# A change to a kernel

A Trainium2 kernel in Tile for eight cores. Each change is traced through the code before it is run; then its result is given, and at the end why.

## The inputs

From the reference program:

~~~python
kernel_name = 'mk_seq_preln_d1_jaxref_r8_99ad74'
_drawn_inputs = setup_float32
def setup_float32(seed: int=0):
    np.random.seed(seed)
    _w = jnp.asarray
    def _L0_attn_setup():
        import jax, jax.numpy as jnp
        import numpy as np
        import math
        HIDDEN = 512
        NUM_HEADS = 32
        HEAD_DIM = HIDDEN // NUM_HEADS
        SCALE = 1.0 / HEAD_DIM
        def _alibi_slopes(n_heads: int) -> np.ndarray:
            cp2 = 2 ** math.floor(math.log2(n_heads))
            base = 2 ** (-2 ** (-(math.log2(cp2) - 3)))
            slopes = base ** np.arange(1, cp2 + 1, dtype=np.float32)
            if cp2 != n_heads:
                extra_base = 2 ** (-2 ** (-(math.log2(2 * cp2) - 3)))
                n_rem = min(cp2, n_heads - cp2)
                extra = extra_base ** np.arange(1, 1 + 2 * n_rem, 2, dtype=np.float32)
                slopes = np.concatenate([slopes, extra])
            return slopes.astype(np.float32)
        key = jax.random.key(0)
        k1, k2, k3, k4, k5 = jax.random.split(key, 5)
        B, S = (2, 256)
        return {'hidden_states': jax.random.normal(k1, (B, S, HIDDEN), dtype=jnp.float32), 'w_attn': jax.random.normal(k2, (HIDDEN, 3 * HIDDEN), dtype=jnp.float32) * 0.02, 'b_attn': jnp.zeros((3 * HIDDEN,), dtype=jnp.float32), 'w_proj': jax.random.normal(k3, (HIDDEN, HIDDEN), dtype=jnp.float32) * 0.02, 'b_proj': jnp.zeros((HIDDEN,), dtype=jnp.float32)}
    _L0_attn_in = _L0_attn_setup()
    def _L0_ffn_setup():
        import jax, jax.numpy as jnp
        import numpy as np
        HIDDEN = 512
        INTER = 1376
        key = jax.random.key(0)
        k0, k1, k2, k3 = jax.random.split(key, 4)
        scale_h = 1.0 / np.sqrt(HIDDEN)
        scale_i = 1.0 / np.sqrt(INTER)
        return {'x': jax.random.normal(k0, (4, 32, HIDDEN), dtype=jnp.float32), 'w_gate': jax.random.normal(k1, (INTER, HIDDEN), dtype=jnp.float32) * scale_h, 'w_up': jax.random.normal(k2, (INTER, HIDDEN), dtype=jnp.float32) * scale_h, 'w_down': jax.random.normal(k3, (HIDDEN, INTER), dtype=jnp.float32) * scale_i}
    _L0_ffn_in = _L0_ffn_setup()
    _d = {'L0_attn_hidden_states': _L0_attn_in['hidden_states'], 'L0_attn_w_attn': _L0_attn_in['w_attn'], 'L0_attn_b_attn': _L0_attn_in['b_attn'], 'L0_attn_w_proj': _L0_attn_in['w_proj'], 'L0_attn_b_proj': _L0_attn_in['b_proj'], 'L0_ffn_w_gate': _L0_ffn_in['w_gate'], 'L0_ffn_w_up': _L0_ffn_in['w_up'], 'L0_ffn_w_down': _L0_ffn_in['w_down']}
    _x0 = _d['L0_attn_hidden_states']
    _d['L0_attn_hidden_states'] = jax.random.normal(jax.random.fold_in(jax.random.key(0), 1), (4, 512, 512), dtype=_x0.dtype)
    del _x0
    return _d
def setup_float32(seed=0):
    import zlib
    import numpy as np
    out = dict(_drawn_inputs(seed))
    spreads = {'L0_attn_b_attn': (0.0, 0.1), 'L0_attn_b_proj': (0.0, 0.1)}
    factors = {}
    for name, (base, spread) in spreads.items():
        noise = np.random.default_rng([zlib.crc32(name.encode()), seed]).standard_normal(out[name].shape)
        drawn = base * np.exp(spread * noise) if base else spread * noise
        out[name] = jnp.asarray(drawn.astype(out[name].dtype))
    for name, factor in factors.items():
        out[name] = (out[name] * factor).astype(out[name].dtype)
    return out
def setup_inputs():
    return {k: jnp.asarray(v).astype(jnp.bfloat16) for k, v in setup_float32(0).items()}
~~~

## The kernel

This version passes the check below.

~~~python
import numpy as np
import ml_dtypes
import concourse.bass as bass
import concourse.tile as tile
from concourse import mybir
from concourse.kernels.custom_comms.operand import get_peer_info
from concourse.libnrt import PhysicalAddress, logical_to_physical_core_id
F32 = mybir.dt.float32
BF16 = mybir.dt.bfloat16
ACT = mybir.ActivationFunctionType
ALU = mybir.AluOpType
PSUM = bass.MemoryType.PSUM
ENG = mybir.EngineType
S, H, NH, HD, P = 512, 512, 32, 16, 128
NL = 16
NIT = 11
VC = 18
EPS = 1e-5
GROUP = [list(range(8))]
KTS = ((0, 1), (2, 3, 0, 1))
def input_shard_spec():
    batch = ("core_a", "core_b")
    return {
        "L0_attn_hidden_states": (batch, None, None),
        "L0_ffn_w_gate": (None, batch),
        "L0_ffn_w_up": (None, batch),
        "L0_ffn_w_down": (batch, None),
    }
def _decay_table():
    slopes = (2.0 ** (-0.25)) ** np.arange(1, NH + 1, dtype=np.float64)
    p = np.arange(P)
    tab = np.zeros((2, P, 4, NL), dtype=np.float64)
    for par in range(2):
        for d in range(4):
            tab[par, :, d, :] = np.exp(slopes[None, NL * par : NL * par + NL] * (p[:, None] - 64 - 128 * d))
    return tab.astype(np.float32)
def _head_masks():
    m = np.zeros((P, 2), dtype=np.float32)
    for p in range(P):
        m[p, (p // 16) % 2] = 1.0 / 16.0
    return m
def vidx(d, kt):
    return (0, 4, 7, 9)[d] + kt
def peer(arm, rank):
    dst = PhysicalAddress.from_phys(
        logical_to_physical_core_id(arm.logical - arm.logical % 8 + rank, 0), node_id=arm.pa.node_id
    )
    info = get_peer_info(arm.pa, dst)
    return {"pid": info.peer_pid, "routing_id": info.peer_routing_id, "dma_engine_mask": info.peer_dma_mask}
def lanes(arm, rank):
    return bin(peer(arm, rank)["dma_engine_mask"]).count("1")
def kernel(tc, ins, outs):
    nc = tc.nc
    out = outs[0]
    x = ins["L0_attn_hidden_states"]
    w_attn, b_attn = ins["L0_attn_w_attn"], ins["L0_attn_b_attn"]
    w_proj, b_proj = ins["L0_attn_w_proj"], ins["L0_attn_b_proj"]
    w_gate, w_up, w_down = ins["L0_ffn_w_gate"], ins["L0_ffn_w_up"], ins["L0_ffn_w_down"]
    ident_d = nc.inline_tensor(np.eye(P, dtype=np.float32).astype(ml_dtypes.bfloat16), name="identc")
    hm_d = nc.inline_tensor(_head_masks(), name="hmc")
    decay_d = nc.inline_tensor(_decay_table(), name="decayc")
    with (
        tc.tile_pool(name="const", bufs=1) as cp,
        tc.tile_pool(name="work", bufs=2) as wp,
        tc.tile_pool(name="prob", bufs=6) as pp,
        tc.tile_pool(name="psc", bufs=2, space=PSUM) as psc,
        tc.tile_pool(name="psa", bufs=2, space=PSUM) as psa,
        tc.tile_pool(name="psv", bufs=2, space=PSUM) as psv,
    ):
        xt = cp.tile([P, 4, H], BF16, name="xt")
        xv = x[0].rearrange("(t p) h -> t p h", p=P)
        for t in range(4):
            (nc.sync if t % 2 == 0 else nc.scalar).dma_start(out=xt[:, t, :], in_=xv[t])
        ident = cp.tile([P, P], BF16, name="ident")
        nc.scalar.dma_start(out=ident[:], in_=ident_d[:])
        par = nc.sync.snap(nc.sync.partition_id() % 2)
        wq = cp.tile([P, 4, 3, 2 * P], BF16, name="wq")
        wq_v = w_attn.rearrange("(k p) (j two c) -> two p k j c", p=P, j=3, two=2)
        wg_n = cp.tile([P, 6, P], BF16, name="wg_n")
        wu_n = cp.tile([P, 6, P], BF16, name="wu_n")
        wd_n = cp.tile([P, 768], BF16, name="wd_n")
        bqk_b = cp.tile([P, 2, 2], BF16, name="bqk_b")
        bqk_v = b_attn.rearrange("(j two c p) -> two p j c", j=3, two=2, p=P)
        bvr = cp.tile([P, 2 * P], BF16, name="bvr")
        nc.gpsimd.memset(bvr[:], 0.0)
        wtab = cp.tile([P, 4, NL], F32, name="wtab")
        for j in (1, 0):
            nc.sync.dma_start(out=wq[:, :, j, :], in_=wq_v[bass.ds(par, 1), :, :, j, :].squeeze(0))
        with nc.allow_non_contiguous_dma(reason="small bias"):
            for j in range(2):
                nc.sync.dma_start(out=bqk_b[:, j, :], in_=bqk_v[bass.ds(par, 1), :, j, :].squeeze(0))
        nc.sync.dma_start(out=wq[:, :, 2, :], in_=wq_v[bass.ds(par, 1), :, :, 2, :].squeeze(0))
        nc.sync.dma_start(out=bvr[0:1, :], in_=b_attn[bass.ds(2 * H + 256 * par, 256)].unsqueeze(0))
        nc.sync.dma_start(out=wtab[:], in_=decay_d[bass.ds(par, 1)].squeeze(0))
        nc.sync.dma_start(out=wg_n[:], in_=w_gate[bass.ds(par * 608, 768), :].rearrange("(m p) h -> p m h", p=P))
        nc.sync.dma_start(out=wu_n[:], in_=w_up[bass.ds(par * 608, 768), :].rearrange("(m p) h -> p m h", p=P))
        nc.sync.dma_start(out=wd_n[:], in_=w_down[:, bass.ds(par * 608, 768)])
        xres = cp.tile([P, 2, H], BF16, name="xres")
        nc.sync.dma_start(
            out=xres[:], in_=x[0].rearrange("(c two p) h -> two p c h", two=2, p=P)[bass.ds(par, 1)].squeeze(0)
        )
        wpj = cp.tile([P, 4, H], BF16, name="wpj")
        nc.sync.dma_start(out=wpj[:], in_=w_proj.rearrange("(k p) h -> p k h", p=P))
        hm = cp.tile([P, 2], F32, name="hm")
        nc.gpsimd.dma_start(out=hm[:], in_=hm_d[:])
        bpr = cp.tile([P, H], BF16, name="bpr")
        nc.gpsimd.memset(bpr[:], 0.0)
        nc.gpsimd.dma_start(out=bpr[0:1, :], in_=b_proj[:].unsqueeze(0))
        mhalf = cp.tile([P, 2], F32, name="mhalf")
        nc.vector.memset(mhalf[:], -0.5)
        warm = cp.tile([P, 512], BF16, name="warm")
        nc.vector.memset(warm[:], 0.0)
        scr = cp.tile([P, 2], F32, name="scr")
        nc.scalar.activation(out=scr[:], in_=mhalf[:], func=ACT.Exp)
        e0 = cp.tile([P, P], BF16, name="e0")
        nc.vector.memset(e0[:], 0.0)
        nc.vector.memset(e0[0:1, :], 1.0)
        vp = cp.tile([P, 10, NL, VC], BF16, name="vp")
        nc.gpsimd.memset(vp[:, :, :, 17:18], 1.0)
        wall = cp.tile([P, 8, 1536], BF16, name="wall")
        wdn = cp.tile([P, 8, 768], BF16, name="wdn")
        xatt = [cp.tile([P, 2, 2, P], BF16, name=f"xatt{c}") for c in range(2)]
        yall = [cp.tile([P, 8, H], BF16, name="yall0")] + [cp.tile([P, 8, H // 2], BF16, name=f"yall1{h}") for h in range(2)]
        att = [cp.tile([P, 2, 2, P], BF16, name=f"att{c}") for c in range(2)]
        wu = psa.tile([P, 512], F32, name="wu", tag="acc")
        for _ in range(11):
            nc.tensor.matmul(wu[:], lhsT=warm[:, 0:P], rhs=warm[:], start=True, stop=True)
        xnT = cp.tile([P, 4, S], BF16, name="xnT")
        xns = []
        for u in range(2):
            mv = wp.tile([P, 2, 2], F32, name="mv", tag="mva")
            for t in range(2):
                st = wp.tile([P, 6], F32, name="st", tag="sta")
                nc.vector.bn_stats(out=st[:], in_=xt[:, 2 * u + t, :])
                nc.vector.bn_aggr(out=mv[:, t, :], in_=st[:])
            rs = wp.tile([P, 2], F32, name="rs", tag="rsa")
            nc.vector.tensor_scalar_add(out=rs[:], in0=mv[:, :, 1], scalar1=EPS)
            nc.gpsimd.tensor_tensor(out=rs[:], in0=rs[:], in1=mhalf[:], op=ALU.pow)
            xns.append((mv, rs))
        def transpose_x(tt, pool, tag):
            mv, rs = xns[tt // 2]
            t = tt % 2
            xn = wp.tile([P, H], BF16, name="xn", tag="xn")
            nc.vector.tensor_scalar(
                out=xn[:], in0=xt[:, tt, :], scalar1=mv[:, t, 0:1], scalar2=rs[:, t : t + 1],
                op0=ALU.subtract, op1=ALU.mult,
            )
            pt = pool.tile([P, 4, P], BF16, name="pt", tag=tag)
            for k in range(4):
                nc.tensor.transpose(pt[:, k, :], xn[:, k * P : (k + 1) * P], ident[:])
            nc.scalar.copy(out=xnT[:, :, tt * P : (tt + 1) * P], in_=pt[:])
        bqk = cp.tile([P, 2, 2], F32, name="bqk")
        qm = cp.tile([P, 2, 4, 2, P], BF16, name="qm")
        kT = cp.tile([P, 2, S], BF16, name="kT")
        def qk_proj(u, i):
            pq = psa.tile([P, 2, 256], F32, name="pq", tag="acc")
            toks = slice(256 * u, 256 * u + 256)
            for j in (1, 0):
                for k in range(4):
                    nc.tensor.matmul(
                        pq[:, j, :], lhsT=wq[:, k, j, i * P : (i + 1) * P], rhs=xnT[:, k, toks], start=k == 0, stop=k == 3
                    )
            nc.scalar.activation(out=kT[:, i, toks], in_=pq[:, 1, :], func=ACT.Identity, bias=bqk[:, 1, i : i + 1])
            for hh in range(2):
                nc.vector.tensor_scalar(
                    out=qm[:, i, 2 * u : 2 * u + 2, hh, :],
                    in0=pq[:, 0, :].rearrange("p (t q) -> p t q", t=2),
                    scalar1=bqk[:, 0, i : i + 1],
                    scalar2=hm[:, hh : hh + 1],
                    op0=ALU.add,
                    op1=ALU.mult,
                )
        def v_proj(kt):
            pv = psa.tile([P, 2 * P], F32, name="pvp", tag="acc")
            for k in range(4):
                nc.tensor.matmul(
                    pv[:], lhsT=xnT[:, k, kt * P : (kt + 1) * P], rhs=wq[:, k, 2, :], start=k == 0, stop=False
                )
            nc.tensor.matmul(pv[:], lhsT=e0[:], rhs=bvr[:], start=False, stop=True)
            for d in range(4 - kt):
                nc.vector.tensor_tensor(
                    out=vp[:, vidx(d, kt), :, 0:16],
                    in0=pv[:].rearrange("p (h d) -> p h d", h=NL),
                    in1=wtab[:, d, :].unsqueeze(2).to_broadcast([P, NL, 16]),
                    op=ALU.mult,
                )
        mine = cp.tile([P, 1536], BF16, name="mine")
        mined = cp.tile([P, 768], BF16, name="mined")
        def weight_prep(j):
            src = (wg_n, wu_n, wd_n)[j]
            pt = psa.tile([P, 6, P], BF16, name="wt", tag="acc")
            for m in range(6):
                blk = src[:, m, :] if j < 2 else src[:, m * P : (m + 1) * P]
                nc.tensor.transpose(pt[:, m, :], blk, ident[:])
            dst = mine[:, j * 768 : (j + 1) * 768] if j < 2 else mined[:]
            nc.vector.tensor_copy(out=dst, in_=pt[:].rearrange("p m q -> p (m q)"))
        def weight_send(cc, dst, src, sem, local):
            inc = cc.remote_dma_broadcast_einops(
                dst[:], src[:], remote_sem=sem, repeat="R p f -> S p R f", local_sem=local
            )
            cc.wait_inc(sem, inc, acquire=[dst[:]])
        def scores(c, i, kt):
            t0 = max(kt, 2 * c)
            n = 2 * P * (2 * c + 2 - t0)
            pts = []
            sc = [psc.tile([P, 2, 512], F32, name="sc", tag="sc") for _ in range(2)]
            for g in range(4):
                rows = slice(32 * g, 32 * g + 32)
                nc.tensor.matmul(
                    sc[g // 2][:, g % 2, 0:n],
                    lhsT=kT[rows, i, kt * P : (kt + 1) * P],
                    rhs=qm[rows, i, t0 : 2 * c + 2, :, :],
                    start=True,
                    stop=True,
                )
            for u in range(2):
                pt = pp.tile([P, 2, 512], BF16, name="pt", tag="pt")
                nc.scalar.activation(out=pt[:, :, 0:n], in_=sc[u][:, :, 0:n], func=ACT.Exp)
                if kt >= 2 * c:
                    dg = pt[:, :, 0 : 2 * P].rearrange("p r (a q) -> p r a q", q=P)
                    nc.gpsimd.affine_select(
                        out=dg, in_=dg, pattern=[[0, 2], [0, 2], [1, P]], compare_op=ALU.is_ge, fill=0.0,
                        base=0, channel_multiplier=-1,
                    )
                pts.append(pt)
            return pts
        def attend(c, i, kt, pts, pv):
            t0 = max(kt, 2 * c)
            for g in range(4):
                for hh in range(2):
                    h = 2 * g + hh
                    for t in range(t0, 2 * c + 2):
                        o = (t - t0) * 2 * P + hh * P
                        nc.tensor.matmul(
                            pv[:, t - 2 * c, h, :],
                            lhsT=pts[g // 2][:, g % 2, o : o + P],
                            rhs=vp[:, vidx(t - kt, kt), 8 * i + h, :],
                            start=kt == KTS[c][0] and g == 0 and hh == 0 and t == t0,
                            stop=kt == KTS[c][-1] and g == 3 and hh == 1 and t == 2 * c + 1,
                        )
        def normalize(c, i, pv):
            rd = wp.tile([P, 2, 8], F32, name="rd", tag="rd")
            nc.vector.reciprocal(out=rd[:], in_=pv[:, :, :, 16])
            nc.vector.tensor_tensor(
                out=att[c][:, :, i, :].rearrange("p t (h d) -> p t h d", d=HD),
                in0=pv[:, :, :, 0:HD],
                in1=rd[:].unsqueeze(3).to_broadcast([P, 2, 8, HD]),
                op=ALU.mult,
            )
        def exchange(cc, c, parts, sem, local):
            n = 0
            for arm in tc.SwitchCoreId([ENG.Pool], n=128):
                r = arm.logical % 8
                pr = r % 2
                to = peer(arm, r ^ 1)
                n = 0
                for i in parts:
                    cc.remote_dma(xatt[c][:, pr, i, :], att[c][:, 1 - pr, i, :], remote_sem=sem, local_sem=local, **to)
                    n += lanes(arm, r ^ 1)
                for i in parts:
                    nc.gpsimd.tensor_copy(out=xatt[c][:, pr, i, :], in_=att[c][:, pr, i, :])
                cc.wait_inc(
                    local, n, acquire_for_writing=[att[c][:, 1 - pr, i, :] for i in parts], block_collective=True
                )
            cc.wait_inc(sem, n, acquire=[xatt[c][:, h, i, :] for h in range(2) for i in parts])
        def send_out(cc, piece, y, sem, local, rows, cols, queues):
            dst = yall[piece]
            for arm in tc.SwitchCoreId([ENG.Pool] + [q.engine for q in queues], n=128):
                r = arm.logical % 8
                to = peer(arm, 0)
                cc.remote_dma(dst[:, r, :], y[:], remote_sem=sem, local_sem=local, **to)
                cc.wait_inc(local, lanes(arm, 0), acquire_for_writing=[y[:]], block_collective=True)
                if r == 0:
                    tot = 0
                    for s in range(8):
                        pa = PhysicalAddress.from_phys(
                            logical_to_physical_core_id(arm.logical + s, 0), node_id=arm.pa.node_id
                        )
                        tot += bin(get_peer_info(pa, arm.pa).peer_dma_mask).count("1")
                    cc.wait_inc(sem, tot, acquire=[dst[:]])
                    for b in range(4):
                        queues[b % len(queues)].dma_start(
                            out=out[b, rows, cols].rearrange("(two p) h -> p two h", two=2),
                            in_=dst[:, 2 * b : 2 * b + 2, :],
                        )
        def post(cc, c, pool, tag, width):
            po = psa.tile([P, 512], F32, name="po", tag="acc")
            nc.tensor.matmul(po[:], lhsT=ident[:], rhs=xres[:, c, :], start=True, stop=False)
            nc.tensor.matmul(po[:], lhsT=e0[:], rhs=bpr[:], start=False, stop=False)
            pt = psa.tile([P, 4, P], BF16, name="ptp", tag="acc")
            attnT = wp.tile([P, 4, P], BF16, name="attnT", tag="attnT")
            for i in range(2):
                for h in range(2):
                    nc.tensor.transpose(pt[:, 2 * h + i, :], xatt[c][:, h, i, :], ident[:])
            nc.vector.tensor_copy(out=attnT[:], in_=pt[:])
            for k in range(4):
                nc.tensor.matmul(po[:], lhsT=attnT[:, k, :], rhs=wpj[:, k, :], start=False, stop=k == 3)
            yield
            st = wp.tile([P, 6], F32, name="st", tag="stb")
            mv = wp.tile([P, 2], F32, name="mv", tag="mvb")
            rs = wp.tile([P, 1], F32, name="rs", tag="rsb")
            xn = wp.tile([P, H], BF16, name="xn2", tag="xn2")
            nc.vector.bn_stats(out=st[:], in_=po[:])
            nc.vector.bn_aggr(out=mv[:], in_=st[:])
            nc.vector.tensor_scalar_add(out=rs[:], in0=mv[:, 1:2], scalar1=EPS)
            nc.gpsimd.tensor_tensor(out=rs[:], in0=rs[:], in1=mhalf[:, 0:1], op=ALU.pow)
            nc.vector.tensor_scalar(
                out=xn[:], in0=po[:], scalar1=mv[:, 0:1], scalar2=rs[:, 0:1], op0=ALU.subtract, op1=ALU.mult
            )
            x1 = wp.tile([P, H], F32, name="x1", tag="x1")
            nc.vector.tensor_copy(out=x1[:], in_=po[:])
            yield
            pt = psa.tile([P, 4, P], BF16, name="pt2", tag="acc")
            for k in range(4):
                nc.tensor.transpose(pt[:, k, :], xn[:, k * P : (k + 1) * P], ident[:])
            x2T = wp.tile([P, 4, P], BF16, name="x2T", tag="x2T")
            nc.vector.tensor_copy(out=x2T[:], in_=pt[:])
            yield
            hT = wp.tile([P, NIT, P], BF16, name="hT", tag="hT")
            for b0 in range(0, NIT, width):
                nb = min(width, NIT - b0)
                pg = pool.tile([P, 2, width, P], F32, name="pg", tag=tag)
                for j in range(2):
                    for b in range(nb):
                        it = b0 + b
                        half, m = (0, it) if it < 5 else (1, it - 5)
                        for k in range(4):
                            o = j * 768 + m * P
                            nc.tensor.matmul(
                                pg[:, j, b, :],
                                lhsT=wall[:, 2 * k + half, o : o + P],
                                rhs=x2T[:, k, :],
                                start=k == 0,
                                stop=k == 3,
                            )
                    if j == 0:
                        yield
                th = wp.tile([P, 4, P], F32, name="th", tag="th")
                nc.scalar.activation(out=th[:, 0:nb, :], in_=pg[:, 0, 0:nb, :], func=ACT.Tanh, scale=0.5)
                nc.vector.scalar_tensor_tensor(
                    out=th[:, 0:nb, :], in0=th[:, 0:nb, :], scalar=1.0, in1=pg[:, 0, 0:nb, :], op0=ALU.add, op1=ALU.mult
                )
                nc.vector.tensor_tensor(out=hT[:, b0 : b0 + nb, :], in0=th[:, 0:nb, :], in1=pg[:, 1, 0:nb, :], op=ALU.mult)
                yield
            ncol = 1 if c == 0 else 2
            w = H // ncol
            for hcol in range(ncol):
                js = 4 // ncol
                pd = psa.tile([P, js, P], F32, name="pd", tag="acc")
                for it in range(NIT):
                    half, m = (0, it) if it < 5 else (1, it - 5)
                    nc.tensor.matmul(
                        pd[:],
                        lhsT=hT[:, it, :],
                        rhs=wdn[:].rearrange("p (j two) f -> p j two f", two=2)[
                            :, js * hcol : js * hcol + js, half, m * P : m * P + P
                        ],
                        start=it == 0,
                        stop=it == NIT - 1,
                    )
                    if it % 4 == 3 and c == 0:
                        yield
                y = wp.tile([P, w], BF16, name="y", tag=f"y{c}")
                nc.vector.scalar_tensor_tensor(
                    out=y[:], in0=pd[:].rearrange("p j q -> p (j q)"), scalar=0.5, in1=x1[:, hcol * w : hcol * w + w],
                    op0=ALU.mult, op1=ALU.add,
                )
                piece = c + hcol
                send_out(
                    cc, piece, y, cc.sems[5 + piece], cc.sems[13 + piece], slice(2 * c * P, (2 * c + 2) * P),
                    slice(hcol * w, hcol * w + w), [nc.sync, nc.scalar] if piece == 2 else [nc.sync],
                )
        def early(cc):
            transpose_x(2, psa, "acc")
            transpose_x(3, psa, "acc")
            yield
            qk_proj(1, 0)
            yield
            qk_proj(1, 1)
            yield
            v_proj(2)
            v_proj(3)
            yield
            for j in range(3):
                weight_prep(j)
                if j == 1:
                    weight_send(cc, wall, mine, cc.sems[0], cc.sems[8])
                yield
            weight_send(cc, wdn, mined, cc.sems[1], cc.sems[9])
            yield
        def pump(gen, n):
            for _ in range(n):
                if next(gen, "end") == "end":
                    return
        with tc.collective(
            replica_groups=GROUP,
            shared_outs=[wall[:], wdn[:], xatt[0][:], xatt[1][:]] + [t[:] for t in yall],
            sems=16,
        ) as cc:
            nc.gpsimd.tensor_copy(out=bqk[:], in_=bqk_b[:])
            transpose_x(0, psv, "pv")
            transpose_x(1, psv, "pv")
            qk_proj(0, 0)
            qk_proj(0, 1)
            for d in range(4):
                n = 4 - d
                v0 = vidx(d, 0)
                nc.gpsimd.tensor_copy(
                    out=vp[:, v0 : v0 + n, :, 16:17],
                    in_=wtab[:, d, :].unsqueeze(1).unsqueeze(3).to_broadcast([P, n, NL, 1]),
                )
            units = [(c, i, kt) for c in range(2) for i in range(2) for kt in KTS[c]]
            pend = scores(*units[0])
            v_proj(0)
            v_proj(1)
            filler = early(cc)
            pvs = {}
            for n, (c, i, kt) in enumerate(units):
                cur = pend
                if n == 3:
                    pump(filler, 1000)
                if n + 1 < len(units):
                    pend = scores(*units[n + 1])
                if (c, i) not in pvs:
                    pvs[c, i] = psv.tile([P, 2, 8, VC], F32, name="pv", tag="pv")
                attend(c, i, kt, cur, pvs[c, i])
                if n < 3:
                    pump(filler, 2)
                if kt == KTS[c][-1]:
                    normalize(c, i, pvs[c, i])
                    if c == 1:
                        if i == 0:
                            for s, (dst, src) in enumerate(((wall, mine), (wdn, mined))):
                                cc.wait_inc(
                                    cc.sems[8 + s], nc.gpsimd.remote_dma_broadcast_local_sem_inc,
                                    acquire_for_writing=[src[:]], block_collective=True,
                                )
                            nc.gpsimd.memset(
                                wdn[0:32].rearrange("p (j two) f -> p j two f", two=2)[:, :, 1, 0:128], 0.0
                            )
                        exchange(cc, 1, [i], cc.sems[3 + i], cc.sems[11 + i])
                    elif i == 1:
                        exchange(cc, 0, [0, 1], cc.sems[2], cc.sems[10])
                        filler = post(cc, 0, psa, "acc", 2)
                if n in (5, 6, 7):
                    pump(filler, 1)
                elif n >= 8:
                    pump(filler, 2)
            pump(filler, 1000)
            pump(post(cc, 1, psc, "sc", 4), 1000)
~~~

## The check

Each version is built for the chip and then run in the instruction-level simulator with its race detector on. The run must end, and the outputs must be finite and agree with the reference within bounds. A version can fail by a data race, a semaphore race, a deadlock, NaN or inf, wrong values, a read of memory that it has not written, or a refusal by the build. The simulator fills memory that was never written with NaN and refuses most reads of bytes that still belong to an earlier tile. Tile gives a tile its slot at its first write; tiles of one tag take their slots in the order in which the code first writes them, while other ready work may be reordered; a deadlock over slots is found when the kernel is built. The race detector takes semaphore waits and drains, with what follows from them, as order. Queue order serves between TensorE's matmuls and transposes, except in the row-tile case below; on another engine it does not order a compute instruction's write after an earlier compute instruction's read, whatever the distance. It also counts as data races, when nothing orders them, two engines on one PSUM bank and 32-partition quadrant, reads included; two matmuls from different row tiles of one tiling mode into one bank and quadrant; and two Pool instructions in which different Q7 cores both read or both write the same 16 partitions, the cores being counted from each operand's start partition. A wait on an engine's compute instruction covers its earlier compute instructions. Most reads of SBUF or PSUM bytes last written under another tensor's name are refused, padding included.

## Change 1, to the kernel above

~~~diff
--- before.py
+++ after.py
@@ -263,13 +263,11 @@
                     local, n, acquire_for_writing=[att[c][:, 1 - pr, i, :] for i in parts], block_collective=True
                 )
             cc.wait_inc(sem, n, acquire=[xatt[c][:, h, i, :] for h in range(2) for i in parts])
-        def send_out(cc, piece, y, sem, local, rows, cols, queues):
+        def send_out(cc, piece, y, sem, rows, cols, queues):
             dst = yall[piece]
-            for arm in tc.SwitchCoreId([ENG.Pool] + [q.engine for q in queues], n=128):
+            for arm in tc.SwitchCoreId([ENG.Pool], n=128):
                 r = arm.logical % 8
-                to = peer(arm, 0)
-                cc.remote_dma(dst[:, r, :], y[:], remote_sem=sem, local_sem=local, **to)
-                cc.wait_inc(local, lanes(arm, 0), acquire_for_writing=[y[:]], block_collective=True)
+                cc.remote_dma(dst[:, r, :], y[:], remote_sem=sem, **peer(arm, 0))
                 if r == 0:
                     tot = 0
                     for s in range(8):
@@ -278,24 +276,29 @@
                         )
                         tot += bin(get_peer_info(pa, arm.pa).peer_dma_mask).count("1")
                     cc.wait_inc(sem, tot, acquire=[dst[:]])
-                    for b in range(4):
-                        queues[b % len(queues)].dma_start(
-                            out=out[b, rows, cols].rearrange("(two p) h -> p two h", two=2),
-                            in_=dst[:, 2 * b : 2 * b + 2, :],
-                        )
-        def post(cc, c, pool, tag, width):
-            po = psa.tile([P, 512], F32, name="po", tag="acc")
+            for two in range(2):
+                queues[two].dma_start(
+                    out=out[:, rows, cols].rearrange("b (two p) h -> two p b h", two=2)[two],
+                    in_=dst[:].rearrange("p (b two) h -> two p b h", two=2)[two],
+                )
+        def post(cc, c, pp_, pg_, width):
+            pool, tag = pp_
+            po = pool.tile([P, 512], F32, name="po", tag=tag)
             nc.tensor.matmul(po[:], lhsT=ident[:], rhs=xres[:, c, :], start=True, stop=False)
             nc.tensor.matmul(po[:], lhsT=e0[:], rhs=bpr[:], start=False, stop=False)
-            pt = psa.tile([P, 4, P], BF16, name="ptp", tag="acc")
+            yield
+            pt = pool.tile([P, 4, P], BF16, name="ptp", tag=tag)
             attnT = wp.tile([P, 4, P], BF16, name="attnT", tag="attnT")
             for i in range(2):
                 for h in range(2):
-                    nc.tensor.transpose(pt[:, 2 * h + i, :], xatt[c][:, h, i, :], ident[:])
-            nc.vector.tensor_copy(out=attnT[:], in_=pt[:])
-            for k in range(4):
-                nc.tensor.matmul(po[:], lhsT=attnT[:, k, :], rhs=wpj[:, k, :], start=False, stop=k == 3)
-            yield
+                    nc.tensor.transpose(pt[:, 2 * i + h, :], xatt[c][:, h, i, :], ident[:])
+                eng = nc.vector.tensor_copy if i == 0 else nc.vector.tensor_copy
+                eng(out=attnT[:, 2 * i : 2 * i + 2, :], in_=pt[:, 2 * i : 2 * i + 2, :])
+            for i in range(2):
+                for h in range(2):
+                    nc.tensor.matmul(
+                        po[:], lhsT=attnT[:, 2 * i + h, :], rhs=wpj[:, 2 * h + i, :], start=False, stop=i + h == 2
+                    )
             st = wp.tile([P, 6], F32, name="st", tag="stb")
             mv = wp.tile([P, 2], F32, name="mv", tag="mvb")
             rs = wp.tile([P, 1], F32, name="rs", tag="rsb")
@@ -304,18 +307,23 @@
             nc.vector.bn_aggr(out=mv[:], in_=st[:])
             nc.vector.tensor_scalar_add(out=rs[:], in0=mv[:, 1:2], scalar1=EPS)
             nc.gpsimd.tensor_tensor(out=rs[:], in0=rs[:], in1=mhalf[:, 0:1], op=ALU.pow)
-            nc.vector.tensor_scalar(
-                out=xn[:], in0=po[:], scalar1=mv[:, 0:1], scalar2=rs[:, 0:1], op0=ALU.subtract, op1=ALU.mult
-            )
             x1 = wp.tile([P, H], F32, name="x1", tag="x1")
-            nc.vector.tensor_copy(out=x1[:], in_=po[:])
-            yield
-            pt = psa.tile([P, 4, P], BF16, name="pt2", tag="acc")
-            for k in range(4):
-                nc.tensor.transpose(pt[:, k, :], xn[:, k * P : (k + 1) * P], ident[:])
+            nc.scalar.copy(out=x1[:], in_=po[:])
+            yield
+            pt = pool.tile([P, 4, P], BF16, name="pt2", tag=tag)
             x2T = wp.tile([P, 4, P], BF16, name="x2T", tag="x2T")
-            nc.vector.tensor_copy(out=x2T[:], in_=pt[:])
-            yield
+            for hf in range(2):
+                eng = nc.vector if hf == 0 else nc.gpsimd
+                cols = slice(256 * hf, 256 * hf + 256)
+                eng.tensor_scalar(
+                    out=xn[:, cols], in0=x1[:, cols], scalar1=mv[:, 0:1], scalar2=rs[:, 0:1],
+                    op0=ALU.subtract, op1=ALU.mult,
+                )
+                for k in (2 * hf, 2 * hf + 1):
+                    nc.tensor.transpose(pt[:, k, :], xn[:, k * P : (k + 1) * P], ident[:])
+                nc.vector.tensor_copy(out=x2T[:, 2 * hf : 2 * hf + 2, :], in_=pt[:, 2 * hf : 2 * hf + 2, :])
+            yield
+            pool, tag = pg_
             hT = wp.tile([P, NIT, P], BF16, name="hT", tag="hT")
             for b0 in range(0, NIT, width):
                 nb = min(width, NIT - b0)
@@ -367,8 +375,8 @@
                 )
                 piece = c + hcol
                 send_out(
-                    cc, piece, y, cc.sems[5 + piece], cc.sems[13 + piece], slice(2 * c * P, (2 * c + 2) * P),
-                    slice(hcol * w, hcol * w + w), [nc.sync, nc.scalar] if piece == 2 else [nc.sync],
+                    cc, piece, y, cc.sems[5 + piece], slice(2 * c * P, (2 * c + 2) * P),
+                    slice(hcol * w, hcol * w + w), [nc.sync, nc.scalar if piece == 2 else nc.sync],
                 )
         def early(cc):
             transpose_x(2, psa, "acc")
@@ -381,12 +389,7 @@
             v_proj(2)
             v_proj(3)
             yield
-            for j in range(3):
-                weight_prep(j)
-                if j == 1:
-                    weight_send(cc, wall, mine, cc.sems[0], cc.sems[8])
-                yield
-            weight_send(cc, wdn, mined, cc.sems[1], cc.sems[9])
+            weight_prep(2)
             yield
         def pump(gen, n):
             for _ in range(n):
@@ -395,13 +398,18 @@
         with tc.collective(
             replica_groups=GROUP,
             shared_outs=[wall[:], wdn[:], xatt[0][:], xatt[1][:]] + [t[:] for t in yall],
-            sems=16,
+            sems=13,
         ) as cc:
             nc.gpsimd.tensor_copy(out=bqk[:], in_=bqk_b[:])
             transpose_x(0, psv, "pv")
             transpose_x(1, psv, "pv")
+            units = [(c, i, kt) for c in range(2) for i in range(2) for kt in KTS[c]]
             qk_proj(0, 0)
+            pend = scores(*units[0])
             qk_proj(0, 1)
+            weight_prep(0)
+            weight_prep(1)
+            weight_send(cc, wall, mine, cc.sems[0], cc.sems[8])
             for d in range(4):
                 n = 4 - d
                 v0 = vidx(d, 0)
@@ -409,8 +417,6 @@
                     out=vp[:, v0 : v0 + n, :, 16:17],
                     in_=wtab[:, d, :].unsqueeze(1).unsqueeze(3).to_broadcast([P, n, NL, 1]),
                 )
-            units = [(c, i, kt) for c in range(2) for i in range(2) for kt in KTS[c]]
-            pend = scores(*units[0])
             v_proj(0)
             v_proj(1)
             filler = early(cc)
@@ -435,16 +441,22 @@
                                     cc.sems[8 + s], nc.gpsimd.remote_dma_broadcast_local_sem_inc,
                                     acquire_for_writing=[src[:]], block_collective=True,
                                 )
+                        exchange(cc, 1, [i], cc.sems[3 + i], cc.sems[11 + i])
+                        if i == 0:
                             nc.gpsimd.memset(
                                 wdn[0:32].rearrange("p (j two) f -> p j two f", two=2)[:, :, 1, 0:128], 0.0
                             )
-                        exchange(cc, 1, [i], cc.sems[3 + i], cc.sems[11 + i])
                     elif i == 1:
                         exchange(cc, 0, [0, 1], cc.sems[2], cc.sems[10])
-                        filler = post(cc, 0, psa, "acc", 2)
+                        weight_send(cc, wdn, mined, cc.sems[1], cc.sems[9])
+                        filler = post(cc, 0, (psa, "acc"), (psa, "acc"), 2)
                 if n in (5, 6, 7):
                     pump(filler, 1)
                 elif n >= 8:
-                    pump(filler, 2)
+                    pump(filler, 1)
+            last = post(cc, 1, (psv, "pv"), (psc, "sc"), 4)
+            pump(last, 1)
+            pump(filler, 4)
+            pump(last, 1)
             pump(filler, 1000)
-            pump(post(cc, 1, psc, "sc", 4), 1000)
+            pump(last, 1000)
~~~

### Trace

Step 1. The diff, hunk by hunk.
- `send_out`: parameter `local`, its `local_sem` and the wait on it go; the switch covers Pool only; the output DMAs move to function level as two transfers split by `two`.
- `post`: pool pairs `pp_` and `pg_`; an early yield after the bias matmuls; `ptp` order 2h+i becomes 2i+h; `attnT` is copied in halves.
- `post`, norm: `x1` by ScalarE; `xn` from `x1`, half on VectorE, half on Pool; transposes and `x2T` copies in halves.
- The call of `send_out` loses an argument; the queue list always has two entries.
- `early`: only `weight_prep(2)` remains; the sends leave.
- `sems=16` becomes 13.
- The body: first scores before `qk_proj(0, 1)`; `weight_prep(0)`, `(1)` and the `wall` send before `v_proj`.
- The `wdn` memset moves behind `exchange(cc, 1, [0])`; the `wdn` send moves behind exchange 0; pumps become 1; `last` is interleaved with `filler`.

Step 2. Semaphore numbers. `wall` uses 0 and 8, `wdn` 1 and 9, exchanges 2, 3, 4 with 10, 11, 12, pieces 5, 6, 7. The highest is 12, and 13 semaphores are declared. No number has two purposes.

Step 3. Is `y` reused under an unfinished send, now that `cc.wait_inc(local, ...)` is gone? Tag `y0` is written once, and tag `y1` twice in a pool of `bufs=2`. No later tile takes those bytes. The remote wait on core 0 still adds the lanes of all eight senders. Whether the builder accepts a `remote_dma` without `local_sem` is in no printed line.

Step 4. Output patterns. `out[:, rows, cols]` is [4, 256, w]; `"b (two p) h -> two p b h"` with index `two` gives [128, 4, w]. `dst` [128, 8, w] viewed `"p (b two) h -> two p b h"` gives the same shape, slot 2b+two. The old slice `2 * b : 2 * b + 2` placed the same slots. For `piece` 0, w is 512; for 1 and 2 it is 256, matching `yall1`. Values on core 0 agree.

Step 5. Which cores run these DMAs? `for two in range(2):` stands at the indentation of `for arm in ...`, so neither the arm nor `if r == 0:` guards it. Core 0 has run `cc.wait_inc(sem, tot, acquire=[dst[:]])`, and the later read of `dst` has that acquire before it. On core 3, the arm sends `dst[:, 3, :]` with `peer(arm, 0)`: the bytes land in core 0's `yall`. Who writes core 3's own `yall0`? The allocation line has no memset, every arm's send goes to `peer(arm, 0)`, rank 0, and besides `dst = yall[piece]` no other line names `yall` except the `shared_outs` list. So on cores 1 to 7 `in_=dst[:]...` reads bytes that nothing wrote. The old code issued these DMAs only where `r == 0`.

Step 6. Does that read matter if only core 0's output is compared? The passing version left the other cores' `out` unwritten, so their outputs are apparently not compared. The read itself remains: 128 partitions of never-written SBUF, which the check names as a failure on its own. How strictly the simulator treats a DMA as such a read is not printed.

Step 7. `post` banks. In `post(0)`, `po` takes one `acc` slot and `ptp` the other; `pt2` needs a free slot, and `ptp`'s is free after the second `attnT` copy, traced earlier. The first `pg` is 2x2x128 fp32, 2 KiB, and follows `po`'s release, after `bn_stats` and `nc.scalar.copy(out=x1[:], in_=po[:])`, both traced earlier. In `last`, `po` is 2 KiB in `pv`, one bank, after `normalize(1, 0)`; `ptp` follows `normalize(1, 1)`. `pg` at width 4 is 4 KiB like `sc`. No cycle over slots appears.

Step 8. Two engines on one bank: transposes of half 1 write `pt` while VectorE copies half 0; ScalarE and `bn_stats` both read `po`. The Trainium skill (PSUM page) calls such overlap a collision, reads included. Both pairs lie within one tile each, where Tile serializes two engines by bank. The bf16 transposes clear bits only in their own bank, so the open `po` group keeps its bits.

Step 9. Projection order. `pt[:, 2*i+h]` holds `xatt[c][:, h, i]`; the matmul pairs `attnT[:, 2*i+h]` with `wpj[:, 2*h+i]`, the former pairing. `stop=i + h == 2` is true only for i=h=1, the last trip. Values hold.

Step 10. Pool's half: `eng.tensor_scalar` reads `x1`, `mv`, `rs`, all SBUF, and writes `xn`, SBUF; no PSUM operand reaches Pool. All start at partition 0, so each Q7 core keeps its own partitions.

Step 11. Weights. `mine` is filled by both preps before the send; `mined` by `weight_prep(2)`. `early` now has five yields: n=0 and n=1 pump two each, n=2 reaches the end, so `mined` precedes the send at n=3. Local waits 8 and 9 stay at n=7, after both sends. Pool's blocking waits follow that core's own sends, and no send needs a later Pool instruction, so no ring of cores forms.

Step 12. Is `wdn` zeroed before use? `post(0)` is pumped at n=5, 6, 7 to its third yield, all before any `wdn` matmul. At n=7 the memset precedes the pump. n=8 to 11 take four yields of the twelve in the `pg` loop, the trailing four more. `pd` comes later, after the memset and after the acquire of `wdn` at n=3.

Step 13. Weighing. Slots, banks, semaphores and values hold on core 0. The unguarded `queues[two].dma_start` is met on cores 1 to 7 on every schedule and reads `yall` bytes that no line writes there. The doubt is whether a plain DMA into an uncompared output counts. By the check's wording it does, so the forecast is a read of unwritten memory; NaN found in transit would be the alternative report.

Verdict before the run: it reads memory that it has not written, or goes out of bounds (chance of passing: 40 in 100).

### Result

The version read memory that it had not written, or went out of bounds.

~~~text
concourse.bass_interp.WorkerFailure: Worker process crashed during simulation: 3 (exit code 1), 4 (exit code 1), 5 (exit code 1), 6 (exit code 1), 7 (exit code 1), 8 (exit code 1)
Worker 3 raised RuntimeError: Attempt to read data for sbuf tensor yall0_163 (id: 28) accessed memory that's uninitialized
(The other workers' errors are in this exception's `raised`, and on stderr.)
~~~

## Trying a fix

Step 5 found this: worker 3's uninitialized `yall0_163` (id 28) is `dst` for `piece` 0, read by the output DMAs outside `if r == 0:`. The repair tried here confines them, for every piece, to core 0's arm, with their queues' engines in the switch, each once.

~~~diff
--- before.py
+++ after.py
@@ -266,5 +266,5 @@
         def send_out(cc, piece, y, sem, rows, cols, queues):
             dst = yall[piece]
-            for arm in tc.SwitchCoreId([ENG.Pool], n=128):
+            for arm in tc.SwitchCoreId([ENG.Pool] + [q.engine for q in queues[: 1 + (piece == 2)]], n=128):
                 r = arm.logical % 8
                 cc.remote_dma(dst[:, r, :], y[:], remote_sem=sem, **peer(arm, 0))
@@ -277,9 +277,9 @@
                         tot += bin(get_peer_info(pa, arm.pa).peer_dma_mask).count("1")
                     cc.wait_inc(sem, tot, acquire=[dst[:]])
-            for two in range(2):
-                queues[two].dma_start(
-                    out=out[:, rows, cols].rearrange("b (two p) h -> two p b h", two=2)[two],
-                    in_=dst[:].rearrange("p (b two) h -> two p b h", two=2)[two],
-                )
+                    for two in range(2):
+                        queues[two].dma_start(
+                            out=out[:, rows, cols].rearrange("b (two p) h -> two p b h", two=2)[two],
+                            in_=dst[:].rearrange("p (b two) h -> two p b h", two=2)[two],
+                        )
         def post(cc, c, pp_, pg_, width):
             pool, tag = pp_
~~~

Only core 0 now reads `yall`, after the wait for all eight senders inside the same arm. Pieces 0 and 1 put Pool and Sync in the switch, piece 2 also Scalar, as the passing version did. The new risk is a second fault hidden by the crash: a race in the reordered weight sends, in the interleaved `post` generators, or from the send without `local_sem`. Each traces as ordered, so a pass is likely. Chance of passing: 82 in 100.

The patched version passed the check.

The pass confirms that stores issued only in rank 0's arm remove the refused read, and the check finds no second fault behind it. It was not run on a chip. The patch cures the fault for all three pieces. It gives up the Pool-only switch and the stores at function level: Sync, and Scalar for piece 2, are in the switch again. Whether each engine must be listed once was not tested.

## Why change 1 failed

The rule is the check's own: a plain DMA may not read SBUF memory that was never written. It applies on each core that issues the store, whatever another core's copy holds. Before the change `if r == 0:` protected these DMAs.

By the code, a chip's rank 0 still waits for `tot` before storing correct data, while the other ranks would copy stale SBUF bytes into outputs that appear not to be compared: only the checker objects (not run on a chip).

The trace in hindsight. Step 5 decided it, and its cause is the right one.

The failing run settles step 6's doubt: a plain DMA read of unwritten SBUF counts, even where that output seems uncompared. It also settles step 3's open point: the build accepted a `remote_dma` without `local_sem`, since the simulation began, and the patched version passes with it. Step 6's remark that other outputs are not compared stays an inference, though the patched version again leaves them unwritten and passes. The message lists workers 3 to 8, so a failure on each of the seven other ranks is not shown.

To carry over. When a store moves out of a per-rank arm of a gather, check, on every rank that now runs it, what writes that rank's own copy of the source buffer, be it the rank itself or a peer; a push to rank 0 fills only rank 0's copy.
